# A change to a kernel

A Trainium2 kernel in Tile for eight cores. Each change is traced through the code before it is run; then its result is given, and at the end why.

## The inputs

From the reference program:

~~~python
kernel_name = 'mk_conv_preact_d1_conv_nchw512_d28a3c'
_drawn_inputs = setup_float32
def setup_float32(seed: int = 0):
    np.random.seed(seed)
    _w = jnp.asarray
    def _rec_inputs():
        import jax
        import jax.numpy as jnp
        _gk = jax.random.key(0)
        x = -0.0002928 + 1 * jax.random.normal(jax.random.fold_in(_gk, 1), (4, 512, 64, 32), jnp.float32)
        return x
    x = _rec_inputs()
    def _L0_conv_setup():
        import jax, jax.numpy as jnp
        import numpy as np
        HEADS = 8
        EPS = 1e-05
        def _layernorm(x, gamma, beta):
            mu = jnp.mean(x, axis=-1, keepdims=True)
            var = jnp.var(x, axis=-1, keepdims=True)
            return (x - mu) * jax.lax.rsqrt(var + EPS) * gamma + beta
        key = jax.random.key(0)
        ks = jax.random.split(key, 4)
        dim = 512
        x = jax.random.normal(ks[0], (4, dim, 64, 32), dtype=jnp.float32)
        w_qkv = jax.random.normal(ks[1], (dim, 3 * dim), dtype=jnp.float32) * dim ** (-0.5)
        b_qkv = jnp.zeros((3 * dim,), jnp.float32)
        w_out = jax.random.normal(ks[2], (dim, dim), dtype=jnp.float32) * dim ** (-0.5)
        b_out = jnp.zeros((dim,), jnp.float32)
        gamma1 = jnp.ones((dim,), jnp.float32)
        beta1 = jnp.zeros((dim,), jnp.float32)
        gamma2 = jnp.ones((dim,), jnp.float32)
        beta2 = jnp.zeros((dim,), jnp.float32)
        return {'x': x, 'w_qkv': w_qkv, 'b_qkv': b_qkv, 'w_out': w_out, 'b_out': b_out, 'gamma1': gamma1, 'beta1': beta1, 'gamma2': gamma2, 'beta2': beta2}
    _L0_conv_all = _L0_conv_setup()
    _L0_conv_in = {k: v for k, v in _L0_conv_all.items() if k in ('w_qkv', 'b_qkv', 'w_out', 'b_out', 'gamma1', 'beta1', 'gamma2', 'beta2', )}
    del _L0_conv_all
    return {
        "x": x,
        "L0_conv_w_qkv": _L0_conv_in["w_qkv"],
        "L0_conv_b_qkv": _L0_conv_in["b_qkv"],
        "L0_conv_w_out": _L0_conv_in["w_out"],
        "L0_conv_b_out": _L0_conv_in["b_out"],
        "L0_conv_gamma1": _L0_conv_in["gamma1"],
        "L0_conv_beta1": _L0_conv_in["beta1"],
        "L0_conv_gamma2": _L0_conv_in["gamma2"],
        "L0_conv_beta2": _L0_conv_in["beta2"],
    }
def setup_float32(seed=0):
    import zlib
    import numpy as np
    out = dict(_drawn_inputs(seed))
    spreads = {'L0_conv_b_qkv': (0.0, 0.1),
     'L0_conv_b_out': (0.0, 0.1),
     'L0_conv_gamma1': (1.0, 0.2),
     'L0_conv_beta1': (0.0, 0.1),
     'L0_conv_gamma2': (1.0, 0.2),
     'L0_conv_beta2': (0.0, 0.1)}
    factors = {}
    for name, (base, spread) in spreads.items():
        noise = np.random.default_rng([zlib.crc32(name.encode()), seed]).standard_normal(out[name].shape)
        drawn = base * np.exp(spread * noise) if base else spread * noise
        out[name] = jnp.asarray(drawn.astype(out[name].dtype))
    for name, factor in factors.items():
        out[name] = (out[name] * factor).astype(out[name].dtype)
    return out
def setup_inputs():
    return {k: jnp.asarray(v).astype(jnp.bfloat16) for k, v in setup_float32(0).items()}
~~~

## The kernel

This version passes the check below.

~~~python
import ml_dtypes
import numpy as np
from concourse import bass, mybir
from concourse.replica_groups import get_cc_xor_peer_info
F32 = mybir.dt.float32
BF16 = mybir.dt.bfloat16
ACT = mybir.ActivationFunctionType
OP = mybir.AluOpType
ENG = mybir.EngineType
C = 512
CT = 4
TOK = 1024
DH = 64
NP = 4
KT = 8
NL = 4
LW = TOK // NL
CHUNKS = [(0, 256), (256, 256), (512, 256), (768, 128), (896, 128)]
NC_ = len(CHUNKS)
LAST = NC_ - 1
OUT = [(256, 1280), (512, 1536), (0, 1792), (768, 1152), (896, 1024)]
GROUPS = [list(range(8))]
SCALE = DH ** -0.5
SAFE_LO = 2.0 ** -60
SAFE_HI = 2.0 ** 60
def input_shard_spec():
    return {"x": (("core_a", "core_b"), None, "hbm", None)}
def kernel(tc, ins, outs):
    nc = tc.nc
    out = outs[0]
    x_d = ins["x"][0].rearrange("c f t -> c (f t)")
    out_d = out.rearrange("b (t p) f w -> b p t (f w)", p=128)
    with (
        tc.tile_pool(name="const", bufs=1) as cp,
        tc.tile_pool(name="work", bufs=2) as wp,
        tc.tile_pool(name="pt", bufs=13) as ptp,
        tc.tile_pool(name="sc", bufs=3, space=bass.MemoryType.PSUM) as scp,
        tc.tile_pool(name="acc", bufs=1, space=bass.MemoryType.PSUM) as accp,
        tc.tile_pool(name="tmp", bufs=1, space=bass.MemoryType.PSUM) as tmpp,
    ):
        x_sb = cp.tile([128, CT, TOK], BF16, name="x_sb")
        xh = cp.tile([128, CT, TOK], BF16, name="xh")
        res = x_sb
        wraw = cp.tile([128, CT, 3 * C], BF16, name="wraw")
        wg = cp.tile([128, CT, 3 * C], BF16, name="wg")
        woraw = cp.tile([128, CT, C], BF16, name="woraw")
        spare = wraw[:].rearrange("p t f -> p (t f)")
        wo = spare[:, 0:CT * C].rearrange("p (t f) -> p t f", t=CT)
        vecs = cp.tile([28, 128], BF16, name="vecs")
        vt = cp.tile([128, 28], F32, name="vt")
        vtb = cp.tile([128, 28], BF16, name="vtb")
        bvb = cp.tile([128, C], BF16, name="bvb")
        vbias = cp.tile([128, C], BF16, name="vbias")
        qb = cp.tile([128, NP], F32, name="qb")
        cvec = cp.tile([128, CT], F32, name="cvec")
        ident = cp.tile([128, 128], BF16, name="ident")
        ones = cp.tile([128, 512], BF16, name="ones")
        onec = cp.tile([128, 128], BF16, name="onec")
        gmat = cp.tile([128, 128], F32, name="gmat")
        eps = cp.tile([128, 1], F32, name="eps")
        stat = cp.tile([128, CT, 2], F32, name="stat")
        stat_r = cp.tile([128, CT, 2], F32, name="stat_r")
        NZ = sum(2 * NP * w // 128 for _, w in CHUNKS)
        rzs = cp.tile([128, NZ], F32, name="rzs")
        unsafe = cp.tile([1, 1], F32, name="unsafe")
        unsafe_r = cp.tile([1, 8, 1], F32, name="unsafe_r")
        unsafe_n = cp.tile([1, 1], mybir.dt.int32, name="unsafe_n")
        ks = [[cp.tile([128, TOK], BF16, name=f"k{s}_{p}") for p in range(NP)] for s in "or"]
        vs = [[cp.tile([128, KT, 2, DH + 1], BF16, name=f"v{s}_{p}") for p in range(NP)] for s in "or"]
        qs = [cp.tile([128, TOK], BF16, name=f"q_{p}") for p in range(NP)]
        o_sb = [spare[:, 2048 + 4 * q0:2048 + 4 * (q0 + w)].rearrange("p (i f) -> p i f", f=C) for q0, w in CHUNKS]
        allf = [cp.tile([128, 7, CT, w], BF16, name=f"allf{i}") for i, (_, w) in enumerate(CHUNKS[:LAST])]
        allf.append(cp.tile([128, 4, CT, 2, CHUNKS[LAST][1]], BF16, name="allfl"))
        fin = [cp.tile([128, CT, w], BF16, name=f"fin{i}")[:] for i, (_, w) in enumerate(CHUNKS[:LAST])]
        fin.append(allf[LAST][:, 0, :, 0, :])
        shared = [stat_r[:], unsafe_r[:]] + [t[:] for t in ks[1]] + [t[:] for t in vs[1]] + [t[:] for t in allf]
        nc.scalar.preload_act_table_set("natural_log_exp_and_others")
        with tc.collective(replica_groups=GROUPS, sems=3 + 2 * NP + 2 * LAST + 2, shared_outs=shared) as cc:
            s_stat, s_k0b, s_u, *rest = cc.sems
            s_k, s_v = rest[:NP], rest[NP:2 * NP]
            s_out = rest[2 * NP:]
            def to_sibling(dst, src, sem):
                n = 0
                for arm in tc.SwitchCoreId([ENG.Pool], n=128):
                    peer = get_cc_xor_peer_info(arm.logical, 1)
                    n = peer.peer_dma_mask.bit_count()
                    cc.remote_dma(dst, src, remote_sem=sem, pid=peer.peer_pid,
                                  routing_id=peer.peer_routing_id, dma_engine_mask=peer.peer_dma_mask)
                cc.wait_inc(sem, n, acquire=[dst])
            def far(r):
                return r >= 4
            def arrivals(base, rs):
                return sum(get_cc_xor_peer_info(base + i, i).peer_dma_mask.bit_count() for i in rs)
            def send(arm, dst, src, sem):
                peer = get_cc_xor_peer_info(arm.logical, arm.logical % 8)
                cc.remote_dma(dst, src, remote_sem=sem, pid=peer.peer_pid, routing_id=peer.peer_routing_id,
                              dma_engine_mask=peer.peer_dma_mask)
            def to_rank0(ci, h):
                w = CHUNKS[ci][1]
                ts = slice(2 * h, 2 * h + 2)
                sem = s_out[2 * ci + h]
                for arm in tc.SwitchCoreId([ENG.Pool, ENG.SP], n=128):
                    r = arm.logical % 8
                    if r:
                        send(arm, allf[ci][:, r - 1, ts], fin[ci][:, ts], sem)
                        continue
                    def put_out(i):
                        o = OUT[ci][i % 2]
                        nc.sync.dma_start(out=out_d[i // 2, :, ts, o:o + w], in_=allf[ci][:, i - 1, ts] if i else fin[ci][:, ts])
                    put_out(0)
                    cc.wait_inc(sem, arrivals(arm.logical, range(1, 8)), acquire=[allf[ci][:, :, ts]])
                    for i in range(1, 8):
                        put_out(i)
            def to_rank0_last():
                o, w, dst = OUT[LAST][0], CHUNKS[LAST][1], allf[LAST]
                near_s, far_s = s_out[-2:]
                for arm in tc.SwitchCoreId([ENG.Pool, ENG.SP], n=128):
                    r = arm.logical % 8
                    if r:
                        for t in range(CT):
                            send(arm, dst[:, r // 2, t, r % 2, :], fin[LAST][:, t], far_s if far(r) else near_s)
                        continue
                    for sem, rs in ((near_s, range(1, 4)), (far_s, range(4, 8))):
                        b0, b1 = rs[0] // 2, rs[-1] // 2 + 1
                        cc.wait_inc(sem, CT * arrivals(arm.logical, rs), acquire=[dst[:, b0:b1]])
                        for i in range(b0, b1):
                            nc.sync.dma_start(out=out_d[i, :, :, o:o + 2 * w], in_=dst[:, i].rearrange("p t h q -> p t (h q)"))
            half = nc.sync.partition_id() % 2
            for t in (3, 0, 1, 2):
                nc.scalar.dma_start(out=x_sb[:, t, 0:512], in_=x_d[128 * t:128 * (t + 1), 256:768])
            x_t = x_d.rearrange("(t p) q -> p t q", p=128)
            nc.sync.dma_start(out=x_sb[:, :, 512:768], in_=x_t[:, :, bass.ds(half * 768, 256)])
            nc.sync.dma_start(out=x_sb[:, :, 768:896], in_=x_t[:, :, bass.ds((1 - half) * 640 + 128, 128)])
            nc.sync.dma_start(out=x_sb[:, :, 896:1024], in_=x_t[:, :, bass.ds((1 - half) * 896, 128)])
            wq_d = ins["L0_conv_w_qkv"].rearrange("(t p) f -> p t f", p=128)
            def load_w(j, a, b):
                nc.sync.dma_start(out=wraw[:, :, C * j + a:C * j + b], in_=wq_d[:, :, C * j + a:C * j + b])
            def load_vec(i, name, n0=0):
                nc.gpsimd.dma_start(out=vecs[4 * i:4 * i + 4, :], in_=ins["L0_conv_" + name][n0:n0 + C].rearrange("(t p) -> t p", p=128))
            load_w(1, 0, 128)
            load_w(0, 0, 128)
            grp = np.arange(128) // 16
            nc.gpsimd.dma_start(out=ident[:], in_=nc.inline_tensor(np.eye(128).astype(ml_dtypes.bfloat16), name="ident_c")[:])
            load_vec(0, "gamma1")
            load_vec(1, "beta1")
            load_vec(5, "b_qkv")
            load_vec(2, "gamma2")
            load_vec(3, "beta2")
            load_vec(4, "b_out")
            nc.gpsimd.dma_start(out=gmat[:], in_=nc.inline_tensor(((grp[:, None] == grp[None, :]) / 32.0).astype(np.float32), name="gmat_c")[:])
            nc.vector.memset(ones[:], 1.0)
            nc.vector.memset(onec[:], 1.0 / C)
            nc.vector.memset(eps[:], 1e-5)
            for p in range(NP):
                nc.vector.memset(vs[0][p][:, :, :, DH:DH + 1], 1.0)
            gam1, bet1, gam2, bet2, bo, bq = (vt[:, 4 * i:4 * i + 4] for i in range(6))
            bet1b, bet2b = vtb[:, 4:8], vtb[:, 12:16]
            def tmp_ps(shape=(128, 512), dt=F32):
                return tmpp.tile(list(shape), dt, name="tmp")
            def scale_w(j, p0, p1, eng, ts=range(CT)):
                for t in ts:
                    cs = slice(C * j + 128 * p0, C * j + 128 * p1)
                    if eng is nc.scalar:
                        nc.scalar.activation(wg[:, t, cs], wraw[:, t, cs], ACT.Copy, scale=gam1[:, t:t + 1])
                    else:
                        eng.tensor_scalar(wg[:, t, cs], wraw[:, t, cs], gam1[:, t:t + 1], None, OP.mult)
            def warm(n, mv=None):
                ps = accp.tile([128, 512], F32, name="acc")
                for _ in range(n):
                    nc.tensor.matmul(ps[:], ones[:, 0:128], ones[:] if mv is None else mv, start=True, stop=True)
            with tc.manual_schedule(engines={ENG.PE, ENG.Activation, ENG.DVE, ENG.Pool}):
                bs = wp.tile([128, 3, 4, 6], F32, name="bs", bufs=1)
                junk = xh[:, 0, 0:512]
                part = wp.tile([128, 3, 2], F32, name="part", bufs=1)
                for t in (0, 1, 2):
                    for j in (0, 1):
                        nc.vector.bn_stats(bs[:, t, j, :], x_sb[:, t, 256 * j:256 * (j + 1)])
                for j, cs in enumerate((slice(0, 512), slice(512, 768), slice(768, 1024))):
                    jk = junk[:, 0:cs.stop - cs.start]
                    nc.scalar.activation(jk, x_sb[:, 3, cs], ACT.Copy, scale=1.0 / TOK, accum_out=part[:, j, 0:1])
                    nc.scalar.activation(jk, x_sb[:, 3, cs], ACT.Square, scale=1.0 / 32.0, accum_out=part[:, j, 1:2])
                for t in (0, 1, 2):
                    nc.vector.bn_stats(bs[:, t, 2, :], x_sb[:, t, 512:768])
                for t in (0, 1, 2):
                    nc.vector.bn_stats(bs[:, t, 3, :], x_sb[:, t, 768:1024])
                nc.vector.tensor_tensor(part[:, 0, :], part[:, 0, :], part[:, 1, :], OP.add)
                for t in (0, 1, 2):
                    nc.vector.bn_aggr(stat[:, t, :], bs[:, t])
                nc.vector.tensor_tensor(stat[:, 3, :], part[:, 0, :], part[:, 2, :], OP.add)
                msq = wp.tile([128, 3], F32, name="msq", bufs=1)
                nc.vector.tensor_tensor(msq[:], stat[:, 0:3, 0], stat[:, 0:3, 0], OP.mult)
                nc.vector.tensor_tensor(stat[:, 0:3, 1], stat[:, 0:3, 1], msq[:], OP.add)
                to_sibling(stat_r[:], stat[:], s_stat)
                warm(6, x_sb[:, 2, 0:512])
                pv = tmp_ps((128, 28), BF16)
                nc.tensor.transpose(pv[:, 0:24], vecs[0:24, :], ident[0:24, 0:24])
                nc.vector.tensor_copy(vtb[:, 0:24], pv[:, 0:24])
                for dst in (wraw[:, 0, C + 128:C + 129], wraw[:, 0, 2 * C:2 * C + 1], bvb[:, 0:1], wraw[:, 0, 128:129], woraw[:, 0, 0:1]):
                    nc.vector.tensor_copy(dst, stat[:, 0, 0:1])
                load_w(2, 0, C)
                load_w(1, 128, C)
                nc.sync.dma_start(out=bvb[:], in_=ins["L0_conv_b_qkv"][2 * C:3 * C].unsqueeze(0).partition_broadcast(128))
                load_w(0, 128, C)
                nc.sync.dma_start(out=woraw[:], in_=ins["L0_conv_w_out"].rearrange("(t p) f -> p t f", p=128))
                nc.vector.tensor_copy(vt[:, 0:24], vtb[:, 0:24])
                def prep_bias(p0, p1, ps=None):
                    if ps is None:
                        ps = tmp_ps((128, NP))
                    for m in range(p0, p1):
                        for t in range(CT):
                            nc.tensor.matmul(ps[:, m:m + 1], wraw[:, t, 128 * m:128 * (m + 1)], bet1b[:, t:t + 1], start=t == 0, stop=t == CT - 1)
                    nc.vector.tensor_tensor(qb[:, p0:p1], ps[:, p0:p1], vt[:, 20 + p0:20 + p1], OP.add)
                warm(4)
                scale_w(0, 0, 1, nc.scalar, (0, 1))
                scale_w(1, 0, 1, nc.vector)
                scale_w(0, 0, 1, nc.vector, (2, 3))
                prep_bias(0, 1)
                def centre_mm(j):
                    m = scp.tile([128, 1024], F32, name="sc")
                    for t in range(CT):
                        nc.tensor.matmul(m[:, 0:128], onec[:], wg[:, t, C * j:C * j + 128], start=t == 0, stop=t == CT - 1)
                    return m
                def centre(j, m):
                    nc.vector.tensor_tensor(wg[:, :, C * j:C * j + 128], wg[:, :, C * j:C * j + 128],
                                            m[:, 0:128].unsqueeze(1).to_broadcast([128, CT, 128]), OP.subtract)
                gp = tmp_ps((128, CT, 2))
                nc.tensor.matmul(gp[:].rearrange("p a b -> p (a b)"), gmat[:], stat[:].rearrange("p a b -> p (a b)"), start=True, stop=False)
                k_mean, q_mean = centre_mm(1), centre_mm(0)
                warm(1)
                nc.tensor.matmul(gp[:].rearrange("p a b -> p (a b)"), gmat[:], stat_r[:].rearrange("p a b -> p (a b)"), start=False, stop=True)
                centre(1, k_mean)
                gv = wp.tile([128, CT], F32, name="gv", bufs=1)
                ga = cp.tile([128, CT], F32, name="ga")
                gd = cp.tile([128, CT], F32, name="gd")
                nc.scalar.activation(gv[:], gp[:, :, 0], ACT.Square)
                nc.vector.tensor_tensor(gv[:], gp[:, :, 1], gv[:], OP.subtract)
                centre(0, q_mean)
                nc.scalar.activation(ga[:], gv[:], ACT.Ln, bias=eps[:])
                nc.scalar.activation(ga[:], ga[:], ACT.Exp, scale=-0.5)
                nc.vector.scalar_tensor_tensor(gd[:], gp[:, :, 0], -1.0, ga[:], OP.mult, OP.mult)
                ln = {}
                def ln_tile(j, n):
                    d = ln.setdefault(j, {})
                    if n not in d:
                        d[n] = wp.tile([128, CT, LW], BF16, name=n, bufs=3)
                def ln_gt(j, ts, eng=nc.vector):
                    cs = slice(LW * j, LW * (j + 1))
                    ln_tile(j, "gt")
                    for t in ts:
                        eng.tensor_scalar(ln[j]["gt"][:, t, :], x_sb[:, t, cs], ga[:, t:t + 1], gd[:, t:t + 1], OP.mult, OP.add)
                def ln_g2(j, ts):
                    ln_tile(j, "g2")
                    gt, g2 = ln[j]["gt"], ln[j]["g2"]
                    nc.vector.tensor_tensor(g2[:, ts, :], gt[:, ts, :], gt[:, ts, :], OP.mult)
                def ln_sq(j, t):
                    ln_tile(j, "g2")
                    nc.scalar.activation(ln[j]["g2"][:, t, :], x_sb[:, t, LW * j:LW * (j + 1)], ACT.Square, scale=ga[:, t:t + 1], bias=gd[:, t:t + 1])
                def ln_sum(j):
                    d = ln[j]
                    if j == 0:
                        d["sm"], d["sq"] = tmp_ps((128, LW))[:], scp.tile([128, 1024], F32, name="sc")[:, 0:LW]
                    elif j in (1, 3):
                        ps = scp.tile([128, 1024], F32, name="sc")
                        d["sm"], d["sq"] = ps[:, 0:LW], ps[:, 512:512 + LW]
                    else:
                        ps = tmp_ps((128, 2, LW))
                        d["sm"], d["sq"] = ps[:, 0, :], ps[:, 1, :]
                    for t in (2, 3, 0, 1):
                        nc.tensor.matmul(d["sm"], onec[:], d["gt"][:, t, :], start=t == 2, stop=t == 1)
                    for t in (0, 1, 2, 3):
                        nc.tensor.matmul(d["sq"], onec[:], d["g2"][:, t, :], start=t == 0, stop=t == 3)
                def ln_m2(j):
                    d = ln[j]
                    d["m2"] = wp.tile([128, LW], F32, name="m2")
                    nc.scalar.activation(d["m2"][:], d["sm"], ACT.Square)
                def ln_mu(j):
                    d = ln[j]
                    d["mu"] = wp.tile([128, LW], BF16, name="mu")
                    nc.scalar.activation(d["mu"][:], d["sm"], ACT.Copy)
                def ln_var(j):
                    d = ln[j]
                    nc.vector.tensor_tensor(d["sq"], d["sq"], d["m2"][:], OP.subtract)
                def ln_rstd(j):
                    d = ln[j]
                    d["rr"] = wp.tile([128, LW], BF16, name="rr")
                    nc.scalar.activation(d["sq"], d["sq"], ACT.Ln, bias=eps[:])
                    nc.scalar.activation(d["rr"][:], d["sq"], ACT.Exp, scale=-0.5)
                def kq_mm(j):
                    d = ln[j]
                    d["kq"] = ps = tmp_ps() if j == 3 else (scp if j == 1 else accp).tile([128, 512], F32, name="sc" if j == 1 else "acc")
                    for i, off in ((0, 0), (1, C)):
                        for t in range(CT):
                            nc.tensor.matmul(ps[:, LW * i:LW * (i + 1)], wg[:, t, off:off + 128], d["gt"][:, t, :], start=t == 0, stop=t == CT - 1)
                def kq_evac(j):
                    ps, rr = ln[j]["kq"], ln[j]["rr"]
                    cs = slice(LW * j, LW * (j + 1))
                    nc.vector.tensor_tensor(qs[0][:, cs], ps[:, 0:LW], rr[:], OP.mult)
                    nc.vector.tensor_scalar(qs[0][:, cs], qs[0][:, cs], qb[:, 0:1], None, OP.add)
                    nc.vector.tensor_tensor(ks[0][0][:, cs], ps[:, LW:2 * LW], rr[:], OP.mult)
                    if j % 2 == 1:
                        h = slice(512 * (j // 2), 512 * (j // 2) + 512)
                        to_sibling(ks[1][0][:, h], ks[0][0][:, h], s_k[0] if j == 1 else s_k0b)
                def ln_xc(j):
                    d = ln[j]
                    xc = d["xc"] = wp.tile([128, CT, LW], BF16, name="xc")
                    nc.vector.tensor_tensor(xc[:], d["gt"][:], d["mu"][:].unsqueeze(1).to_broadcast([128, CT, LW]), OP.subtract)
                def ln_xh(j):
                    d = ln[j]
                    for t in range(CT):
                        nc.gpsimd.tensor_tensor(xh[:, t, LW * j:LW * (j + 1)], d["xc"][:, t, :], d["rr"][:], OP.mult)
                def k_piece(p, j, also=None):
                    cs = slice(LW * j, LW * (j + 1))
                    ps = tmp_ps((128, LW + NP))
                    for t in range(CT):
                        nc.tensor.matmul(ps[:, 0:LW], wg[:, t, C + 128 * p:C + 128 * (p + 1)], xh[:, t, cs], start=t == 0, stop=t == CT - 1)
                    if also:
                        also(ps[:, LW:LW + NP])
                    nc.vector.tensor_copy(ks[0][p][:, cs], ps[:, 0:LW])
                    if j == NL - 1:
                        to_sibling(ks[1][p][:], ks[0][p][:], s_k[p])
                def q_piece(p, j):
                    cs = slice(LW * j, LW * (j + 1))
                    ps = tmp_ps((128, LW))
                    for t in range(CT):
                        nc.tensor.matmul(ps[:], wg[:, t, 128 * p:128 * (p + 1)], xh[:, t, cs], start=t == 0, stop=t == CT - 1)
                    nc.vector.tensor_scalar(qs[p][:, cs], ps[:], qb[:, p:p + 1], None, OP.add)
                def v_piece(p, j, ps=None):
                    if ps is None:
                        ps = tmp_ps((128, 2, 2, DH))
                    for i in range(2):
                        tt = 2 * j + i
                        for t in range(CT):
                            nc.tensor.matmul(ps[:, i].rearrange("p h d -> p (h d)"), xh[:, t, 128 * tt:128 * (tt + 1)],
                                             wg[:, t, 2 * C + 128 * p:2 * C + 128 * (p + 1)], start=t == 0, stop=t == CT - 1)
                    for i in range(2):
                        nc.vector.tensor_tensor(vs[0][p][:, 2 * j + i, :, 0:DH], ps[:, i],
                                                vbias[:, 128 * p:128 * (p + 1)].rearrange("p (h d) -> p h d", h=2), OP.add)
                    if j == NL - 1:
                        to_sibling(vs[1][p][:], vs[0][p][:], s_v[p])
                def nunits(c):
                    return 16 * CHUNKS[c][1] // 512
                accs = {}
                hs = [cp.tile([128, w // 128, NP, 6], F32, name=f"hs{c}") for c, (_, w) in enumerate(CHUNKS)]
                pts = {}
                def tiles_of(c, u):
                    n = 512 // CHUNKS[c][1]
                    s, k0 = divmod(n * u, KT)
                    return s, range(k0, k0 + n)
                def qk(n):
                    c, p, u = n
                    q0, w = CHUNKS[c]
                    s, kts = tiles_of(c, u)
                    ps = scp.tile([128, 1024], F32, name="sc")
                    for i, kt in enumerate(kts):
                        for hh in range(2):
                            rows = slice(64 * hh, 64 * hh + 64)
                            nc.tensor.matmul(ps[:, 512 * hh + w * i:512 * hh + w * (i + 1)], ks[s][p][rows, 128 * kt:128 * (kt + 1)],
                                             qs[p][rows, q0:q0 + w], start=True, stop=True)
                    pt = ptp.tile([128, 2, 512], BF16, name="pt")
                    nc.scalar.activation(pt[:].rearrange("p h k -> p (h k)"), ps[:], ACT.Exp, scale=SCALE)
                    pts[n] = pt
                def pv_(n):
                    c, p, u = n
                    q0, w = CHUNKS[c]
                    nq = w // 128
                    s, kts = tiles_of(c, u)
                    last = nunits(c) - 1
                    if u == 0:
                        end = (c, p) == (LAST, NP - 1)
                        accs[c, p] = (scp if end else accp).tile([128, nq, 2, DH + 1], F32, name="sc" if end else "acc")
                    acc, pt = accs[c, p], pts.pop(n)
                    for i, kt in enumerate(kts):
                        for hh in range(2):
                            for qt in range(nq):
                                nc.tensor.matmul(acc[:, qt, hh, :], pt[:, hh, w * i + 128 * qt:w * i + 128 * (qt + 1)],
                                                 vs[s][p][:, kt, hh, :], start=u == 0 and i == 0 and hh == 0 and qt == 0,
                                                 stop=u == last and i == len(kts) - 1, skip_group_check=True)
                    if u == last:
                        z0 = 2 * NP * q0 // 128 + 2 * nq * p
                        rz = rzs[:, z0:z0 + 2 * nq].rearrange("p (q h o) -> p q h o", h=2, o=1)
                        nc.vector.reciprocal(rz, acc[:, :, :, DH:DH + 1])
                        nc.vector.tensor_tensor(
                            o_sb[c][:, :, 128 * p:128 * (p + 1)].rearrange("p q (h d) -> p q h d", h=2),
                            acc[:, :, :, 0:DH], rz.to_broadcast([128, nq, 2, DH]), OP.mult)
                        for i in range(nq):
                            nc.vector.bn_stats(hs[c][:, i, p, :], o_sb[c][:, i, 128 * p:128 * (p + 1)])
                def count_safe():
                    low = wp.tile([128, NZ], F32, name="low", bufs=1)
                    good = wp.tile([128, 1], BF16, name="good", bufs=1)
                    nc.vector.tensor_single_scalar(low[:], rzs[:], SAFE_LO, OP.is_ge)
                    nc.vector.scalar_tensor_tensor(low[:], rzs[:], SAFE_HI, low[:], OP.is_le, OP.mult, accum_out=good[:])
                    return good
                def tell_unsafe(good):
                    ps = tmp_ps((1, 1))
                    nc.tensor.matmul(ps[:], ones[:, 0:1], good[:], start=True, stop=True)
                    nc.vector.tensor_scalar(unsafe[:], ps[:], -1.0, 128.0 * NZ, OP.mult, OP.add)
                    n = cc.remote_dma_broadcast_einops(unsafe_r[:], unsafe[:], remote_sem=s_u, repeat="R p f -> S p R f")
                    cc.wait_inc(s_u, n, acquire=[unsafe_r[:]])
                def finish_chunk(c):
                    q0, w = CHUNKS[c]
                    nq = w // 128
                    osb = o_sb[c]
                    on = wp.tile([128, nq, C], BF16, name="gt", bufs=3)
                    onT = wp.tile([128, CT, w], BF16, name="g2", bufs=3)
                    mv = wp.tile([128, nq, 2], F32, name="mv")
                    rs = wp.tile([128, nq], F32, name="rs")
                    def stats():
                        for i in range(nq):
                            nc.vector.bn_aggr(mv[:, i, :], hs[c][:, i])
                    def norm_ln():
                        nc.scalar.activation(rs[:], mv[:, :, 1], ACT.Ln, bias=eps[:])
                    def norm():
                        nc.scalar.activation(rs[:], rs[:], ACT.Exp, scale=-0.5)
                        for i in range(nq):
                            nc.vector.tensor_scalar(on[:, i, :], osb[:, i, :], mv[:, i, 0:1], rs[:, i:i + 1], OP.subtract, OP.mult)
                    def tr():
                        tp = tmp_ps((128, CT, w), BF16)
                        for i in range(nq):
                            for t in range(CT):
                                nc.tensor.transpose(tp[:, t, 128 * i:128 * (i + 1)], on[:, i, 128 * t:128 * (t + 1)], ident[:])
                        nc.vector.tensor_copy(onT[:], tp[:])
                    def proj(ct0, n):
                        ps = tmp_ps((128, n, w))
                        for i in range(n):
                            for t in range(CT):
                                nc.tensor.matmul(ps[:, i, :], wo[:, t, 128 * (ct0 + i):128 * (ct0 + i + 1)], onT[:, t, :], start=t == 0, stop=t == CT - 1)
                        nc.vector.tensor_tensor(fin[c][:, ct0:ct0 + n, :], ps[:], res[:, ct0:ct0 + n, q0:q0 + w], OP.add)
                        if (ct0 + n) % 2 == 0:
                            to_rank0(c, ct0 // 2)
                    def tail():
                        out_ps = [scp.tile([128, 2, w], F32, name="sc") for _ in range(2)]
                        for h in range(2):
                            for i in range(2):
                                nc.tensor.matmul(out_ps[h][:, i], ident[:], res[:, 2 * h + i, q0:q0 + w], start=i == 0, stop=False, skip_group_check=True)
                        stats()
                        warm(3)
                        norm_ln()
                        good = count_safe()
                        norm()
                        tell_unsafe(good)
                        tp = [accp.tile([128, 2, w], BF16, name="acc"), scp.tile([128, 2, w], BF16, name="sc")]
                        for t in range(CT):
                            nc.tensor.transpose(tp[t // 2][:, t % 2, :], on[:, 0, 128 * t:128 * (t + 1)], ident[:])
                        nc.vector.tensor_copy(onT[:, 0:2, :], tp[0][:])
                        nc.scalar.activation(onT[:, 2:4, :], tp[1][:], ACT.Copy)
                        for h in range(2):
                            for t in range(CT):
                                for i in range(2):
                                    ct = 2 * h + i
                                    nc.tensor.matmul(out_ps[h][:, i], wo[:, t, 128 * ct:128 * (ct + 1)], onT[:, t, :],
                                                     start=False, stop=t == CT - 1, skip_group_check=True)
                        nc.vector.tensor_copy(fin[c][:, 0:2], out_ps[0][:])
                        nc.scalar.activation(fin[c][:, 2:4], out_ps[1][:], ACT.Copy)
                        to_rank0_last()
                    if c == LAST:
                        return [tail]
                    n = 1 if w == 256 else 2
                    return [stats, norm_ln, norm, tr] + [lambda ct=ct: proj(ct, n) for ct in range(0, CT, n)]
                def prep_wo(t):
                    nc.vector.tensor_scalar(wo[:, t, :], woraw[:, t, :], gam2[:, t:t + 1], None, OP.mult)
                def prep_cvec(ps):
                    for m in range(CT):
                        for t in range(CT):
                            nc.tensor.matmul(ps[:, m:m + 1], woraw[:, t, 128 * m:128 * (m + 1)], bet2b[:, t:t + 1], start=t == 0, stop=t == CT - 1)
                    nc.vector.tensor_tensor(cvec[:], ps, bo, OP.add)
                    nc.vector.tensor_tensor(cvec[:], cvec[:], bet1, OP.add)
                def prep_res(t, j):
                    cs = slice(LW * j, LW * (j + 1))
                    xg = wp.tile([128, LW], BF16, name="xg")
                    nc.gpsimd.tensor_scalar(xg[:], xh[:, t, cs], gam1[:, t:t + 1], cvec[:, t:t + 1], OP.mult, OP.add)
                    nc.gpsimd.tensor_tensor(res[:, t, cs], xg[:], x_sb[:, t, cs], OP.add)
                def vbias_mm():
                    ps = tmp_ps()
                    for t in range(CT):
                        nc.tensor.matmul(ps[:], bet1b[:, t:t + 1].to_broadcast([128, 128]), wraw[:, t, 2 * C:3 * C], start=t == 0, stop=t == CT - 1)
                    return ps
                ln_gt(2, range(CT), nc.gpsimd)
                scale_w(2, 0, 1, nc.gpsimd)
                ln_gt(0, (2, 3, 0, 1))
                for t in range(2):
                    ln_sq(0, t)
                ln_g2(0, slice(2, 4))
                warm(6)
                ln_sum(0)
                ln_sq(2, 0)
                ln_m2(0)
                kq_mm(0)
                ln_gt(1, (2, 3))
                ln_sq(1, 0)
                ln_var(0)
                ln_rstd(0)
                ln_gt(1, (0, 1))
                ln_g2(1, slice(1, 4))
                ln_sum(1)
                ln_mu(0)
                ln_m2(1)
                kq_mm(1)
                kq_evac(0)
                ln_var(1)
                ln_rstd(1)
                ln_mu(1)
                ln_g2(2, slice(1, 4))
                qk((0, 0, 0))
                ln_sum(2)
                ln_xc(0)
                ln_xh(0)
                scale_w(1, 1, NP, nc.gpsimd, (0,))
                kq_evac(1)
                ln_m2(2)
                ln_mu(2)
                qk((1, 0, 0))
                ln_var(2)
                ln_rstd(2)
                qk((0, 0, 1))
                kq_mm(2)
                ln_xc(1)
                ln_xh(1)
                ln_xc(2)
                ln_xh(2)
                qk((1, 0, 1))
                vb = vbias_mm()
                kq_evac(2)
                ln_gt(3, range(CT))
                ln_g2(3, slice(0, 4))
                nc.vector.tensor_tensor(vbias[:], vb[:], bvb[:], OP.add)
                qk((2, 0, 0))
                qk((0, 0, 2))
                ln_sum(3)
                ln_m2(3)
                ln_mu(3)
                qk((1, 0, 2))
                ln_var(3)
                kq_mm(3)
                ln_rstd(3)
                ln_xc(3)
                qk((2, 0, 1))
                scale_w(1, 1, NP, nc.vector, (1, 2, 3))
                kq_evac(3)
                ln_xh(3)
                qk((2, 0, 2))
                qk((0, 0, 3))
                v_piece(0, 0, accp.tile([128, 2, 2, DH], F32, name="acc"))
                v_piece(0, 1, accp.tile([128, 2, 2, DH], F32, name="acc"))
                head = [(0, 0, 0), (0, 0, 1), (1, 0, 0), (1, 0, 1), (0, 0, 2), (1, 0, 2), (2, 0, 0), (2, 0, 1), (2, 0, 2), (0, 0, 3)]
                order = [(1, 0, 3), (2, 0, 3)] + [(c, 0, u) for c in range(3) for u in range(4, 8)]
                order += [(c, p, u) for p in range(1, NP) for c in range(3) for u in range(8)]
                order += [(c, p, u) for c in (3, 4) for p in range(NP) for u in range(4)]
                pv_order = [(c, p, u) for p in range(NP) for c in range(3) for u in range(8)]
                pv_order += [(c, p, u) for c in (3, 4) for p in range(NP) for u in range(4)]
                nb = (len(order) + 1) // 2
                done = set(head)
                fill = {}
                first, mid = {}, {}
                load = {}
                def put(j, f, cost=1):
                    while load.get(j, 0) + cost > 1:
                        j += 1
                    load[j] = load.get(j, 0) + cost
                    fill.setdefault(j, []).append(f)
                    return j
                for i in range(4):
                    put(i, lambda i=i: scale_w(2, 1, NP, nc.vector, (i,)), 0)
                    put(i + 2, lambda i=i: scale_w(0, 1, NP, nc.vector, (i,)), 0)
                put(0, lambda: v_piece(0, 2))
                put(1, lambda: v_piece(0, 3))
                also = {(1, 1): lambda ps: prep_bias(1, NP, ps), (2, 3): prep_cvec}
                for p in range(1, NP):
                    b = 8 + 12 * (p - 1)
                    seq = [lambda i=i, p=p: k_piece(p, i, also.get((p, i))) for i in range(NL)]
                    seq += [lambda i=i, p=p: v_piece(p, i) for i in range(NL)]
                    seq.insert(4 if p == 1 else 5, lambda p=p: q_piece(p, 0))
                    start, step = (2, 1) if p == 1 else (b - 10, 10 / 9)
                    if p == 1:
                        put(10, lambda: q_piece(1, 1))
                    for i, f in enumerate(seq):
                        put(int(start + step * i), f)
                    for i in range(1 + (p == 1), 3):
                        put(b + 4 * i - 3, lambda i=i, p=p: q_piece(p, i))
                for t in range(CT):
                    put(19 + t, lambda t=t: prep_wo(t), 0)
                for i in range(CT * NL):
                    put(20 + i, lambda i=i: prep_res(i % CT, i // CT), 0)
                for p in range(NP):
                    put(32 + p, lambda p=p: q_piece(p, 3))
                k = 0
                for j in range(nb + 40):
                    if k == len(pv_order) and j >= nb and not fill and not first:
                        break
                    avail = set(done)
                    for f in first.pop(j, []):
                        f()
                    for i, n in enumerate(order[2 * j:2 * j + 2]):
                        qk(n)
                        done.add(n)
                        if i == 0:
                            for f in mid.pop(j, []):
                                f()
                    fs = fill.pop(j, [])
                    for f in fs:
                        f()
                    lag = len(done) - k
                    m = 3 if lag > 4 and (load.get(j, 0) == 0 or j > nb - 24) else 2
                    ended = False
                    for _ in range(m):
                        if not ended and k < len(pv_order) and pv_order[k] in (avail if j < nb else done):
                            c, p, u = pv_order[k]
                            pv_(pv_order[k])
                            k += 1
                            ended = u == nunits(c) - 1
                            if p == NP - 1 and u == nunits(c) - 1:
                                if c < NC_ - 1:
                                    st_, nl, nm, tr, *pj = finish_chunk(c)
                                    st_()
                                    mid.setdefault(j + 1, []).append(nl)
                                    first.setdefault(j + 2, []).append(nm)
                                    jj = put(j + 3, tr, 0.9)
                                    for g in pj:
                                        jj = put(jj + 1, g)
                                else:
                                    for g in finish_chunk(c):
                                        g()
                with nc.allow_low_precision("count of rows"):
                    nc.vector.tensor_reduce(unsafe_n[:], unsafe_r[:].rearrange("p r f -> p (r f)"), mybir.AxisListType.X, OP.add)
        def attend_shifted(at):
            cols = bass.ds(at, 128)
            qt = wp.tile([128, NP, 128], BF16, name="xc")
            o = wp.tile([128, C], BF16, name="gt", bufs=3)
            for p in range(NP):
                mx = wp.tile([128, 2, 2], F32, name="mx")
                nm = wp.tile([128, 2], BF16, name="nm")
                row = wp.tile([1, 256], BF16, name="row")
                nc.vector.tensor_copy(qt[:, p, :], qs[p][:, cols])
                for hh in range(2):
                    rows = slice(64 * hh, 64 * hh + 64)
                    for s in range(2):
                        ps = scp.tile([128, 1024], F32, name="sc")
                        for i in range(2):
                            nc.tensor.matmul(ps[:, 512 * i:512 * (i + 1)], qt[rows, p, :], ks[s][p][rows, 512 * i:512 * (i + 1)], start=True, stop=True)
                        nc.vector.reduce_max(mx[:, hh, s:s + 1], ps[:], axis=mybir.AxisListType.X)
                nc.vector.tensor_tensor(mx[:, :, 0], mx[:, :, 0], mx[:, :, 1], OP.max)
                nc.vector.tensor_scalar(nm[:], mx[:, :, 0], -1.0, None, OP.mult)
                ps = tmp_ps((1, 256))
                for hh in range(2):
                    nc.tensor.matmul(ps[:, 128 * hh:128 * (hh + 1)], nm[:, hh:hh + 1], ident[:], start=True, stop=True)
                nc.vector.tensor_copy(row[:], ps[:])
                acc = accp.tile([128, 2, DH + 1], F32, name="acc")
                for u in range(4):
                    s, k0 = divmod(4 * u, KT)
                    ps = scp.tile([128, 1024], F32, name="sc")
                    for hh in range(2):
                        rows = slice(64 * hh, 64 * hh + 64)
                        for i in range(4):
                            dst = ps[:, 512 * hh + 128 * i:512 * hh + 128 * (i + 1)]
                            nc.tensor.matmul(dst, ks[s][p][rows, 128 * (k0 + i):128 * (k0 + i + 1)], qt[rows, p, :], start=True, stop=False)
                            nc.tensor.matmul(dst, ones[0:1, 0:128], row[:, 128 * hh:128 * (hh + 1)], start=False, stop=True)
                    pt = ptp.tile([128, 2, 512], BF16, name="pt")
                    nc.scalar.activation(pt[:].rearrange("p h k -> p (h k)"), ps[:], ACT.Exp, scale=SCALE)
                    for i in range(4):
                        for hh in range(2):
                            nc.tensor.matmul(acc[:, hh, :], pt[:, hh, 128 * i:128 * (i + 1)], vs[s][p][:, k0 + i, hh, :],
                                             start=u == 0 and i == 0 and hh == 0, stop=u == 3 and i == 3, skip_group_check=True)
                rz = wp.tile([128, 2, 1], F32, name="rz")
                nc.vector.reciprocal(rz[:], acc[:, :, DH:DH + 1])
                nc.vector.tensor_tensor(o[:, 128 * p:128 * (p + 1)].rearrange("p (h d) -> p h d", h=2),
                                        acc[:, :, 0:DH], rz[:].to_broadcast([128, 2, DH]), OP.mult)
            bs = wp.tile([128, 6], F32, name="bs2", bufs=4)
            mv = wp.tile([128, 2], F32, name="mv")
            rs = wp.tile([128, 1], F32, name="rs")
            on = wp.tile([128, C], BF16, name="g2", bufs=3)
            onT = wp.tile([128, CT, 128], BF16, name="xc")
            nc.vector.bn_stats(bs[:], o[:])
            nc.vector.bn_aggr(mv[:], bs[:])
            nc.scalar.activation(rs[:], mv[:, 1:2], ACT.Ln, bias=eps[:])
            nc.scalar.activation(rs[:], rs[:], ACT.Exp, scale=-0.5)
            nc.vector.tensor_scalar(on[:], o[:], mv[:, 0:1], rs[:], OP.subtract, OP.mult)
            tp = tmp_ps((128, CT, 128), BF16)
            for t in range(CT):
                nc.tensor.transpose(tp[:, t, :], on[:, 128 * t:128 * (t + 1)], ident[:])
            nc.vector.tensor_copy(onT[:], tp[:])
            ps = tmp_ps((128, CT, 128))
            for ct in range(CT):
                for t in range(CT):
                    nc.tensor.matmul(ps[:, ct, :], wo[:, t, 128 * ct:128 * (ct + 1)], onT[:, t, :], start=t == 0, stop=t == CT - 1)
            nc.vector.tensor_tensor(xh[:, :, cols], ps[:], res[:, :, cols], OP.add)
        any_unsafe = nc.values_load(unsafe_n[:], engines=[ENG.PE, ENG.Activation, ENG.DVE, ENG.Pool, ENG.SP],
                                    skip_runtime_bounds_check_because="a count that only selects a branch")
        with tc.If(any_unsafe > 0, preferred_fallthrough_block=False):
            with tc.For_i(0, TOK, 128) as at:
                attend_shifted(at)
            with tc.collective(replica_groups=GROUPS, sems=1, shared_outs=[t[:] for t in allf]) as cc2:
                (s_a,) = cc2.sems
                for arm in tc.SwitchCoreId([ENG.Pool], n=128):
                    r = arm.logical % 8
                    base = arm.logical - r
                    if r:
                        peer = get_cc_xor_peer_info(arm.logical, r)
                        for ci, (q0, w) in enumerate(CHUNKS):
                            for t in range(CT):
                                dst = allf[ci][:, r - 1, t, :] if ci < LAST else allf[ci][:, r // 2, t, r % 2, :]
                                cc2.remote_dma(dst, xh[:, t, q0:q0 + w], remote_sem=s_a, pid=peer.peer_pid,
                                               routing_id=peer.peer_routing_id, dma_engine_mask=peer.peer_dma_mask)
                        continue
                    cc2.wait_entry_barrier(synchronizes=[])
                    n = sum(get_cc_xor_peer_info(base + i, i).peer_dma_mask.bit_count() for i in range(1, 8))
                    cc2.wait_inc(s_a, n * NC_ * CT, acquire=[t[:] for t in allf])
                    for ci, (q0, w) in enumerate(CHUNKS):
                        for i in range(8):
                            o = OUT[ci][i % 2]
                            if not i:
                                src = xh[:, :, q0:q0 + w]
                            elif ci < LAST:
                                src = allf[ci][:, i - 1]
                            else:
                                src = allf[ci][:, i // 2, :, i % 2, :]
                            nc.gpsimd.dma_start(out=out_d[i // 2, :, :, o:o + w], in_=src)
~~~

## The check

Each version is built for the chip and then run in the instruction-level simulator with its race detector on. The run must end, and the outputs must be finite and agree with the reference within bounds. A version can fail by a data race, a semaphore race, a deadlock, NaN or inf, wrong values, a read of memory that it has not written, or a refusal by the build. The simulator fills memory that was never written with NaN and refuses most reads of bytes that still belong to an earlier tile. Tile gives a tile its slot at its first write; tiles of one tag take their slots in the order in which the code first writes them, while other ready work may be reordered; a deadlock over slots is found when the kernel is built.

## Change 1, to the kernel above

~~~diff
--- before.py
+++ after.py
@@ -540,9 +540,10 @@
                 qk((2, 0, 2))
                 qk((0, 0, 3))
                 v_piece(0, 0, accp.tile([128, 2, 2, DH], F32, name="acc"))
+                qk((1, 0, 3))
                 v_piece(0, 1, accp.tile([128, 2, 2, DH], F32, name="acc"))
-                head = [(0, 0, 0), (0, 0, 1), (1, 0, 0), (1, 0, 1), (0, 0, 2), (1, 0, 2), (2, 0, 0), (2, 0, 1), (2, 0, 2), (0, 0, 3)]
-                order = [(1, 0, 3), (2, 0, 3)] + [(c, 0, u) for c in range(3) for u in range(4, 8)]
+                head = [(0, 0, 0), (0, 0, 1), (1, 0, 0), (1, 0, 1), (0, 0, 2), (1, 0, 2), (2, 0, 0), (2, 0, 1), (2, 0, 2), (0, 0, 3), (1, 0, 3)]
+                order = [(2, 0, 3)] + [(c, 0, u) for c in range(3) for u in range(4, 8)]
                 order += [(c, p, u) for p in range(1, NP) for c in range(3) for u in range(8)]
                 order += [(c, p, u) for c in (3, 4) for p in range(NP) for u in range(4)]
                 pv_order = [(c, p, u) for p in range(NP) for c in range(3) for u in range(8)]
~~~

### Trace

1. The diff, in order.
 - Hunk line 1 adds `qk((1, 0, 3))` between the two `v_piece(0, ...)` calls: one "sc" PSUM tile, one "pt" tile, reads of `ks[0][0]` and `qs[0]`.
 - Hunk line 2 appends `(1, 0, 3)` to `head`, so `done` starts at 11 entries instead of 10.
 - Hunk line 3 removes `(1, 0, 3)` from `order`, so each later entry moves down one index. No semaphore, shape or tag changes.

2. Operands of the moved call. `tiles_of(1, 3)`: n = 2, divmod(6, 8) gives s = 0 and kts 6, 7, so `ks[0][0]` columns 768:1024, written by `kq_evac(3)`. Its queries are `qs[0]` columns 256:512, written by `kq_evac(1)`. Both calls stand earlier in the code. Its "sc" slot (3 bufs) needs only the Exp of an earlier qk. Nothing is unwritten here.

3. Does the "pt" pool of 13 overflow? Outstanding tiles are len(done) − k. Before, j=0 reached 12.
 - Now j=0 gives 11 + 2 = 13, then `pv_` runs (0,0,0) and (0,0,1), leaving 11.
 - j=1: 13, then 11. j=2: (0,0,7) and (1,0,4) make 13; `pv_` takes (0,0,4) and (0,0,5), both in `avail`.
 - j=3: 13; (0,0,6) and (0,0,7) are available.
 - `ended` breaks only at group ends: eight units are consumed as 2,2,2,2 or 3,2,2,1, never more than four trips, during which eight qk tiles are added. A four-unit group takes 2,2 or 3,1.
 The peak stays at 13, which the pool's 13 slots hold. The deadlock question closes.

4. Is nb altered? `order` had 2 + 12 + 72 + 32 = 118 entries, so nb = 59; now there are 117, and (117+1)//2 = 59. Unchanged.

5. Does the shift carry a qk ahead of its producer? Within trip j the loop runs `for i, n in enumerate(order[2 * j:2 * j + 2])` first and `fs = fill.pop(j, [])` afterwards. A piece filled at j therefore serves qk calls only from j+1.
 - New indices: 0 is (2,0,3); 1–4 (0,0,4..7); 5–8 (1,0,4..7); 9–12 (2,0,4..7); 13 is (0,1,0).
 - Index 13 lies in trip 6, second place. Formerly (0,1,0) had index 14, trip 7.

6. The fill for p = 1. `start, step = (2, 1)`, and `seq.insert(4 if p == 1 else 5, ...)` makes the sequence k0, k1, k2, k3, q0, v0, v1, v2, v3. Loads before it: trips 0 and 1 hold `v_piece(0, 2)` and `v_piece(0, 3)`, trip 10 holds `q_piece(1, 1)`; the `scale_w` puts cost 0.
 - k0 to k3 go to trips 2 to 5.
 - q0, which is `q_piece(1, 0)`, goes to trip 6, with no load pushing it.
 Formerly, trip 6 filled q0 and trip 7 read it, with nothing to spare. Now both are in trip 6, qk first.

7. Who else writes `qs[1]` columns 0:256? `kq_evac` writes only `qs[0]`; `q_piece(p, j)` writes `qs[p][:, cs]`; there is no memset. So `qk((0, 1, 0))` runs matmuls with `qs[p][rows, q0:q0 + w]` for p=1, q0=0, w=256, before any write of that tile in the code. `k_piece(1, 0)` at trip 2 has covered the key side. Dependencies follow program order, so the later `q_piece` becomes a write after this read, not its producer. PE is under `manual_schedule`, and the Trainium skill's TensorE page says matmuls start and complete in program order, so the read cannot slip past its producer.

8. Remaining places. (0,1,1) at index 14, trip 7, is after q0. Sibling keys for p=0 come from `kq_evac(1)` and `kq_evac(3)`, sent before the loop, so (0,0,4) at trip 0, which reads columns 0:256, is ordered behind the wait of `kq_evac(1)`. Later groups need no further ruling.

9. Forecast. The early read of `qs[1]` is fixed by trace-time list order and holds on every schedule. It precedes any output. Since `qs[1]` has no earlier write or slot, the likely report is a read of memory never written; NaN passing through Exp is the second form.

Verdict before the run: it reads memory that it has not written, or goes out of bounds (chance of passing: 3 in 100).

### Result

The version read memory that it had not written, or went out of bounds.

~~~text
concourse.bass_interp.WorkerFailure: Worker process crashed during simulation: 1 (exit code 1), 2 (exit code 1), 3 (exit code 1), 4 (exit code 1), 5 (exit code 1), 6 (exit code 1), 7 (exit code 1), 8 (exit code 1)
Worker 1 raised RuntimeError: Attempt to read data for sbuf tensor q_1_152 (id: 46) accessed memory that's uninitialized
(The other workers' errors are in this exception's `raised`, and on stderr.)
~~~

## Trying a fix

Steps 5 to 7 found it: `q_1_152` is `qs[1]`, read in trip 6. Step 8 missed three more late `q_piece` calls: (1, 1) in trip 10, (2, 0) in 18, (2, 1) in 22. Restoring the old pairing of `order` with trips mends all four.

~~~diff
--- before.py
+++ after.py
@@ -591,5 +591,5 @@
                     for f in first.pop(j, []):
                         f()
-                    for i, n in enumerate(order[2 * j:2 * j + 2]):
+                    for i, n in enumerate(order[max(2 * j - 1, 0):2 * j + 1]):
                         qk(n)
                         done.add(n)
~~~

Trip 0 now issues only `(2, 0, 3)`; trip j issues indices 2j-1 and 2j, the pairs it had before the change. Trip 58 ends at index 116, so all 117 entries are issued with nb = 59. After trip 0's qk, `done` holds 12 as before, so the `pv_` sequence and the "pt" count return. `qk((1, 0, 3))` stays between the `v_piece` calls, with its operands already written. Little risk remains in that placement. Chance of passing: 95 in 100.

The patched version passed the check.

The run confirms that the patched version passes the check; it was not run on a chip. The patch cures the fault: it changes which trip issues each odd-indexed unit and adds no wait. It gives up one of the two units of trip 0, which now issues one, and keeps the early `qk((1, 0, 3))`. Moving `q_piece(1, 0)` earlier in `seq` would mend only the first read; `q_piece(1, 1)`, `q_piece(2, 0)` and `q_piece(2, 1)` would need moving too.

## Why change 1 failed

The rule comes from the code: the loop issues the `qk(n)` calls of a trip before `fs = fill.pop(j, [])`, so a query piece has to be filled at least one trip before its first use. Before the change `(0, 1, 0)` stood in trip 7, one trip after its fill, and nothing else protected it.

A chip would be harmed (not run): the scores would come from whatever bytes the buffer held, because the dependence recorded is the later write after the read.

The trace in hindsight. Steps 5 to 7 decided it. The last sentence of step 8 is false: "Later groups need no further ruling". Three more units read queries in the trip that fills them: `(1, 1, 0)`, index 21, trip 10; `(0, 2, 0)`, index 37, trip 18, where the loads push `q_piece(2, 0)`; `(1, 2, 0)`, index 45, trip 22, where `q_piece(2, 1)` lands. These came after the reported read, so the first run did not reach them. The patched version keeps those indices and issues them in trips 11, 19 and 23. The first result settles that the read fails as uninitialized before any NaN report. Step 3's list of counts is false too: from trip 36 on (`j > nb - 24`, with nb = 59) the eight-unit groups of p = 3 are consumed as 3,3,2; its bound of four trips and its peak of 13 stand. No step rested on left-out lines.

To carry over. When an entry leaves or enters a list issued a fixed number per trip, recompute the trip of every later first use and compare it with the trip in which its producer is filled, after load pushes and with the in-trip order of uses and fills.
